# Gated phase: gate column folded into the hop products with a new PSUM bank map; one-matmul output bias; ScalarE stage order in the first two dense phases

A Trainium2 kernel in raw Bass, reviewed for correctness before it was run.

## The reference

~~~python
import numpy as np
import jax
import jax.numpy as jnp
def _softmax(x, axis=-1):
    return jax.nn.softmax(x, axis=axis)
def _gelu(x):
    return jax.nn.gelu(x, approximate=True)
def _silu(x):
    return jax.nn.silu(x)
def _sigmoid(x):
    return jax.nn.sigmoid(x)
def _layernorm(x, axis=-1, eps=1e-05):
    m = jnp.mean(x, axis=axis, keepdims=True)
    v = jnp.var(x, axis=axis, keepdims=True)
    return (x - m) / jnp.sqrt(v + eps)
def _scatter_add(tgt, idx, src, axis=0):
    return tgt.at[idx].add(src)
def _segment_sum(src, seg, n):
    return jax.ops.segment_sum(src, seg, n)
kernel_name = 'mk_gnn_resnorm_d2_gnn_r32_39159b'
def setup_inputs(seed: int=0):
    np.random.seed(seed)
    _w = jnp.asarray
    def _rec_inputs():
        import jax
        import jax.numpy as jnp
        _gk = jax.random.key(seed)
        x = -0.000202 + 1 * jax.random.normal(jax.random.fold_in(_gk, 1), (50000, 128), jnp.float32)
        src = jax.random.randint(jax.random.fold_in(_gk, 2), (25000,), 0, 50000, jnp.int32)
        dst = jnp.minimum((50000 * jax.random.uniform(jax.random.fold_in(_gk, 3), (25000,)) ** 2.0).astype(jnp.int32), 49999)
        _o = jnp.argsort(dst, stable=True)
        src = src[_o]
        dst = dst[_o]
        edge_weight = jax.random.uniform(jax.random.fold_in(_gk, 12), (25000,), jnp.float32, 0.0, 0.999998)
        return (x, src, dst, edge_weight)
    x, src, dst, edge_weight = _rec_inputs()
    def _L0_gnn_setup():
        import jax, jax.numpy as jnp
        import numpy as np
        N_NODES = 50000
        N_EDGES = 25000
        NODE_DIM = 128
        HIDDEN = 128
        N_LAYERS = 2
        EPS = 1e-05
        def _layer_norm(h, gamma, beta):
            mu = jnp.mean(h, axis=-1, keepdims=True)
            var = jnp.mean(jnp.square(h - mu), axis=-1, keepdims=True)
            return (h - mu) * jax.lax.rsqrt(var + EPS) * gamma + beta
        key = jax.random.key(seed)
        ks = jax.random.split(key, 12)
        s = 0.05
        x = jax.random.normal(ks[0], (N_NODES, NODE_DIM), jnp.float32)
        edge_index = jax.random.randint(ks[1], (2, N_EDGES), 0, N_NODES, dtype=jnp.int64)
        W_enc = jax.random.normal(ks[2], (HIDDEN, NODE_DIM), jnp.float32) * s
        b_enc = jnp.zeros((HIDDEN,), jnp.float32)
        Wm1 = jax.random.normal(ks[3], (N_LAYERS, HIDDEN, 2 * HIDDEN), jnp.float32) * s
        bm1 = jnp.zeros((N_LAYERS, HIDDEN), jnp.float32)
        Wm2 = jax.random.normal(ks[4], (N_LAYERS, HIDDEN, HIDDEN), jnp.float32) * s
        bm2 = jnp.zeros((N_LAYERS, HIDDEN), jnp.float32)
        Wu = jax.random.normal(ks[5], (N_LAYERS, HIDDEN, 2 * HIDDEN), jnp.float32) * s
        bu = jnp.zeros((N_LAYERS, HIDDEN), jnp.float32)
        gamma = jnp.ones((N_LAYERS, HIDDEN), jnp.float32)
        beta = jnp.zeros((N_LAYERS, HIDDEN), jnp.float32)
        W_out = jax.random.normal(ks[6], (HIDDEN, HIDDEN), jnp.float32) * s
        b_out = jnp.zeros((HIDDEN,), jnp.float32)
        return {'x': x, 'edge_index': edge_index, 'W_enc': W_enc, 'b_enc': b_enc, 'Wm1': Wm1, 'bm1': bm1, 'Wm2': Wm2, 'bm2': bm2, 'Wu': Wu, 'bu': bu, 'gamma': gamma, 'beta': beta, 'W_out': W_out, 'b_out': b_out}
    _L0_gnn_all = _L0_gnn_setup()
    _L0_gnn_in = {k: v for k, v in _L0_gnn_all.items() if k in ('W_enc', 'b_enc', 'Wm1', 'bm1', 'Wm2', 'bm2', 'Wu', 'bu', 'gamma', 'beta', 'W_out', 'b_out')}
    del _L0_gnn_all
    def _L1_gnn_setup():
        import jax, jax.numpy as jnp
        import numpy as np
        N = 3125
        E = 31250
        F_IN = 128
        F_OUT = 64
        NHOP = 2
        def _xavier(k, shape, gain=1.414):
            fan_in, fan_out = shape
            std = gain * np.sqrt(2.0 / (fan_in + fan_out))
            return (jax.random.normal(k, shape) * std).astype(jnp.float32)
        def _spmm(row, col, val, v, n):
            return jax.ops.segment_sum(val[:, None] * v[col], row, num_segments=n)
        def _adaptive_enc(y, fc, bf):
            g = jax.nn.sigmoid(y @ fc + bf)
            return jnp.where(y < 0, 0.0, y) + g * jnp.where(y > 0, 0.0, y)
        key = jax.random.key(seed)
        ks = jax.random.split(key, 8)
        x = jax.random.normal(ks[0], (N, F_IN), jnp.float32)
        edge_index = jax.random.randint(ks[1], (2, E), 0, N)
        edge_attr = jax.random.uniform(ks[2], (E,), jnp.float32)
        W0 = _xavier(ks[3], (F_IN, F_OUT))
        W1 = _xavier(ks[4], (F_IN, F_OUT))
        b0 = jnp.zeros((F_OUT,), jnp.float32)
        b1 = jnp.zeros((F_OUT,), jnp.float32)
        fc0 = _xavier(ks[5], (F_OUT, 1))
        fc1 = _xavier(ks[6], (F_OUT, 1))
        bf0 = jnp.zeros((1,), jnp.float32)
        bf1 = jnp.zeros((1,), jnp.float32)
        return dict(x=x, edge_index=edge_index, edge_attr=edge_attr, W0=W0, b0=b0, W1=W1, b1=b1, fc0=fc0, bf0=bf0, fc1=fc1, bf1=bf1)
    _L1_gnn_all = _L1_gnn_setup()
    _L1_gnn_in = {k: v for k, v in _L1_gnn_all.items() if k in ('W0', 'b0', 'W1', 'b1', 'fc0', 'bf0', 'fc1', 'bf1')}
    del _L1_gnn_all
    return {'x': x, 'src': src, 'dst': dst, 'edge_weight': edge_weight, 'L0_gnn_W_enc': _L0_gnn_in['W_enc'], 'L0_gnn_b_enc': _L0_gnn_in['b_enc'], 'L0_gnn_Wm1': _L0_gnn_in['Wm1'], 'L0_gnn_bm1': _L0_gnn_in['bm1'], 'L0_gnn_Wm2': _L0_gnn_in['Wm2'], 'L0_gnn_bm2': _L0_gnn_in['bm2'], 'L0_gnn_Wu': _L0_gnn_in['Wu'], 'L0_gnn_bu': _L0_gnn_in['bu'], 'L0_gnn_gamma': _L0_gnn_in['gamma'], 'L0_gnn_beta': _L0_gnn_in['beta'], 'L0_gnn_W_out': _L0_gnn_in['W_out'], 'L0_gnn_b_out': _L0_gnn_in['b_out'], 'L1_gnn_W0': _L1_gnn_in['W0'], 'L1_gnn_b0': _L1_gnn_in['b0'], 'L1_gnn_W1': _L1_gnn_in['W1'], 'L1_gnn_b1': _L1_gnn_in['b1'], 'L1_gnn_fc0': _L1_gnn_in['fc0'], 'L1_gnn_bf0': _L1_gnn_in['bf0'], 'L1_gnn_fc1': _L1_gnn_in['fc1'], 'L1_gnn_bf1': _L1_gnn_in['bf1']}
def reference(x, src, dst, edge_weight, L0_gnn_W_enc, L0_gnn_b_enc, L0_gnn_Wm1, L0_gnn_bm1, L0_gnn_Wm2, L0_gnn_bm2, L0_gnn_Wu, L0_gnn_bu, L0_gnn_gamma, L0_gnn_beta, L0_gnn_W_out, L0_gnn_b_out, L1_gnn_W0, L1_gnn_b0, L1_gnn_W1, L1_gnn_b1, L1_gnn_fc0, L1_gnn_bf0, L1_gnn_fc1, L1_gnn_bf1):
    import jax
    import jax.numpy as jnp
    def _L0_gnn_ref(x, edge_index, W_enc, b_enc, Wm1, bm1, Wm2, bm2, Wu, bu, gamma, beta, W_out, b_out):
        import jax, jax.numpy as jnp
        import numpy as np
        N_NODES = 50000
        N_EDGES = 25000
        NODE_DIM = 128
        HIDDEN = 128
        N_LAYERS = 2
        EPS = 1e-05
        def _layer_norm(h, gamma, beta):
            mu = jnp.mean(h, axis=-1, keepdims=True)
            var = jnp.mean(jnp.square(h - mu), axis=-1, keepdims=True)
            return (h - mu) * jax.lax.rsqrt(var + EPS) * gamma + beta
        row, col = (edge_index[0], edge_index[1])
        h = x @ W_enc.T + b_enc
        for l in range(N_LAYERS):
            m = jnp.concatenate([h[row], h[col]], axis=-1)
            m = jax.nn.relu(m @ Wm1[l].T + bm1[l])
            m = m @ Wm2[l].T + bm2[l]
            agg = jax.ops.segment_sum(m, col, num_segments=N_NODES)
            upd = jnp.concatenate([h, agg], axis=-1) @ Wu[l].T + bu[l]
            h = _layer_norm(h + upd, gamma[l], beta[l])
        return h @ W_out.T + b_out
    def _L1_gnn_ref(x, edge_index, edge_attr, W0, b0, W1, b1, fc0, bf0, fc1, bf1):
        import jax, jax.numpy as jnp
        import numpy as np
        N = 3125
        E = 31250
        F_IN = 128
        F_OUT = 64
        NHOP = 2
        def _xavier(k, shape, gain=1.414):
            fan_in, fan_out = shape
            std = gain * np.sqrt(2.0 / (fan_in + fan_out))
            return (jax.random.normal(k, shape) * std).astype(jnp.float32)
        def _spmm(row, col, val, v, n):
            return jax.ops.segment_sum(val[:, None] * v[col], row, num_segments=n)
        def _adaptive_enc(y, fc, bf):
            g = jax.nn.sigmoid(y @ fc + bf)
            return jnp.where(y < 0, 0.0, y) + g * jnp.where(y > 0, 0.0, y)
        n = x.shape[0]
        row, col = (edge_index[0], edge_index[1])
        ones = jnp.ones((n, 1), x.dtype)
        params = [(W0, b0, fc0, bf0), (W1, b1, fc1, bf1)]
        outs = []
        for hop in range(NHOP):
            W, b, fc, bf = params[hop]
            h = x @ W
            agg, deg = (h, ones)
            for _ in range(hop + 1):
                agg = _spmm(row, col, edge_attr, agg, n)
                deg = _spmm(row, col, edge_attr, deg, n)
            safe_deg = jnp.where(deg > 0, deg, 1.0)
            y = jnp.where(deg > 0, agg / safe_deg, 0.0)
            y = y + b
            outs.append(_adaptive_enc(y, fc, bf))
        return jnp.concatenate(outs, axis=1)
    edge_index = jnp.stack([src, dst])
    x = _layernorm(x + _L0_gnn_ref(x, edge_index, L0_gnn_W_enc, L0_gnn_b_enc, L0_gnn_Wm1, L0_gnn_bm1, L0_gnn_Wm2, L0_gnn_bm2, L0_gnn_Wu, L0_gnn_bu, L0_gnn_gamma, L0_gnn_beta, L0_gnn_W_out, L0_gnn_b_out), axis=-1)
    x = _layernorm(x + _L1_gnn_ref(x, edge_index, edge_weight, L1_gnn_W0, L1_gnn_b0, L1_gnn_W1, L1_gnn_b1, L1_gnn_fc0, L1_gnn_bf0, L1_gnn_fc1, L1_gnn_bf1), axis=-1)
    return x
_drawn_inputs = setup_inputs
def setup_inputs(seed=0):
    import zlib
    import numpy as np
    out = dict(_drawn_inputs(seed))
    spreads = {'L0_gnn_b_enc': (0.0, 0.1),
     'L0_gnn_bm1': (0.0, 0.37),
     'L0_gnn_bm2': (0.0, 0.1),
     'L0_gnn_bu': (0.0, 0.1),
     'L0_gnn_gamma': (1.0, 0.2),
     'L0_gnn_beta': (0.0, 0.1),
     'L0_gnn_b_out': (0.0, 0.1),
     'L1_gnn_b0': (0.0, 0.1),
     'L1_gnn_b1': (0.0, 0.1)}
    factors = {}
    for name, (base, spread) in spreads.items():
        noise = np.random.default_rng([zlib.crc32(name.encode()), seed]).standard_normal(out[name].shape)
        drawn = base * np.exp(spread * noise) if base else spread * noise
        out[name] = jnp.asarray(drawn.astype(out[name].dtype))
    for name, factor in factors.items():
        out[name] = (out[name] * factor).astype(out[name].dtype)
    return out
~~~

## The kernel before

This version passed the check below.

Parts that the change does not touch are left out, as marked.

~~~python
from contextlib import ExitStack
import concourse.bass as bass
from concourse import mybir
F32 = mybir.dt.float32
BF16 = mybir.dt.bfloat16
I32 = mybir.dt.int32
ALU = mybir.AluOpType
ACT = mybir.ActivationFunctionType
AX = mybir.AxisListType
P = 128
D = 128
W = D + 1
EPS = 1e-5
BATCH = 7
SKIP = 1 << 17
DIGIT = 256
QUAD = 4
RING = 4
def graph_kernel(nc, x, src, dst, edge_weight, W_enc, b_enc, Wm1, bm1, Wm2, bm2, Wu, bu, gamma, beta,
                 W_out, b_out, W0, b0, W1, b1, fc0, bf0, fc1, bf1, out):
    N = x.shape[0]
    E = src.shape[0]
    T = -(-E // (P * 2 * BATCH)) * 2 * BATCH
    IT = T // (2 * BATCH)
    FULL = E // T
    REST = E - FULL * T
    HEAD = N + 1
    TAIL = HEAD + P
    ZROWS = 16
    TR = -(-(TAIL + P) // (P * ZROWS)) * P * ZROWS
    ZDMAS = TR // (P * ZROWS)
    ROWS = QUAD * P
    UNITS = -(-N // ROWS)
    LAST = N - ROWS
    assert T < DIGIT and N < DIGIT * DIGIT
    with ExitStack() as ctx:
        def sb(name, shape, dt=F32):
            return ctx.enter_context(nc.sbuf_tensor(name, shape, dt))
        def sem(name):
            return ctx.enter_context(nc.semaphore(name))
        def dram(name, shape):
            return nc.dram_tensor(name, shape, F32, kind="Internal").ap()
# ... lines 43 to 48 left out
        by_src = dram("by_src", [P * T, 4])
        ident = sb("ident", [P, P])
        ones = sb("ones", [P, P])
        before = sb("before", [P, P])
        upto = sb("upto", [P, P])
        ident_b = sb("ident_b", [P, P], BF16)
        ones_b = sb("ones_b", [P, P], BF16)
        before_b = sb("before_b", [P, P], BF16)
        notbefore_b = sb("notbefore_b", [P, P], BF16)
        digits_i = sb("digits_i", [P, DIGIT], I32)
        digits_b = sb("digits_b", [P, DIGIT], BF16)
        part_i = sb("part_i", [P, 1], I32)
        head_row = sb("head_row", [P, 1])
        tail_row = sb("tail_row", [P, 1])
        eps = sb("eps", [P, 1])
        zeros = sb("zeros", [P, ZROWS * W])
        nat = sb("nat", [P, 12, D])
        wT = sb("wT", [P, 9, D])
        gates = sb("gates", [P, 2, 64])
        cols = sb("cols", [P, 7])
        rows = sb("rows", [P, 7, D])
        bfs = sb("bfs", [P, 2])
        resid = sb("resid", [P, 2, D])
        scaleL = sb("scaleL", [P, 2, D])
        colsB = sb("colsB", [P, 5, D])
        ww = sb("ww", [P, 16, D])
        bias5 = sb("bias5", [5, 2, QUAD, D])
        raw = sb("raw", [P, 2, T], I32)
        raw_w = sb("raw_w", [P, T])
        edges = sb("edges", [P, T, 4])
        keyf = sb("keyf", [P, T])
        digit_i = sb("digit_i", [P, T], I32)
        digit_f = sb("digit_f", [P, T])
        tmp1 = sb("tmp1", [P, T])
# ... lines 83 to 104 left out
        base_b = sb("base_b", [P, 2, DIGIT], BF16)
        junk = sb("junk", [P, DIGIT])
        rank = sb("rank", [P, 2, BATCH])
        rank_i = sb("rank_i", [P, 3, BATCH], I32)
# ... lines 109 to 122 left out
        rin = sb("rin", [P, RING, QUAD, W])
        res = sb("res", [P, RING, QUAD, D])
        aT = sb("aT", [P, 2, 2, QUAD, P])
        cntT = sb("cntT", [5, 2, P])
        stats = sb("stats", [P, 2, RING, QUAD, 6])
        mv = sb("mv", [P, 2, RING, QUAD, 2])
        sd = sb("sd", [P, 2, RING, QUAD])
        rstd = sb("rstd", [P, 2, RING, QUAD])
        shift = sb("shift", [P, RING, QUAD])
        n2 = sb("n2", [P, 2, QUAD, D])
        n2T = sb("n2T", [P, 2, QUAD, P])
        vout = sb("vout", [P, RING, QUAD, D])
        dg = sb("dg", [P, RING, 4, QUAD, 2])
        yy = sb("yy", [P, RING, 2, QUAD, D])
        tt = sb("tt", [P, RING, 3, QUAD, 2])
        wfc = sb("wfc", [P, 2])
        cfc = sb("cfc", [P, 2])
        b3f = sb("b3f", [1, 3, D])
        b3b = sb("b3b", [1, 3, QUAD, D], BF16)
        ps = ctx.enter_context(nc.psum_tensor("ps", [P, 8, 512], F32))
        s_load = sem("s_load")
        s_edge = sem("s_edge")
        s_fill = sem("s_fill")
        s_zero = sem("s_zero")
        s_zero2 = sem("s_zero2")
        s_c0 = sem("s_c0")
        s_const = sem("s_const")
        s_wt = sem("s_wt")
        s_wte = sem("s_wte")
        s_wd = sem("s_wd")
        s_wm = sem("s_wm")
        s_wme = sem("s_wme")
        s_wdone = sem("s_wdone")
        s_dve = sem("s_dve")
# ... lines 157 to 164 left out
        LOADS = 24
        def flat(v, n):
            return v.rearrange("(a n) -> a n", a=1).to_broadcast([P, n])
        class SortPass:
            def __init__(self, name):
# ... lines 170 to 183 left out
        s_whole = sem("s_whole")
        counts = ps[:, 7, 0:DIGIT]
        next_total = ps[:, 7, DIGIT:2 * DIGIT]
        def digits(dve, target, shift):
            link(dve, dve.tensor_copy(digit_i[:, :], edges[:, :, 0]))
# ... lines 189 to 203 left out
        def totals_tensor(pe, ph):
            for h in range(2):
                pe.matmul(ps[:, 7, :], ones_b[:, :], zeros_b[:, :], start=(h == 0), stop=False,
                          skip_group_check=True).then_inc(ph.used1, 1)
            with pe.Fori(0, IT) as i:
                for h in range(2):
# ... lines 210 to 214 left out
            pe.matmul(counts, ones_b[:, :], zeros_b[:, 0:DIGIT], start=False, stop=False,
                      skip_group_check=True).then_inc(ph.total, 1)
        def bases_vector(dve, ph, total):
            dve.wait_ge(ph.total, 1)
# ... lines 219 to 237 left out
        def ranks_vector(dve, ph, i, h, first, low):
# ... lines 239 to 251 left out
            if low:
# ... lines 253 to 262 left out
                dve.scalar_tensor_tensor(out=positions[:, bass.ds(t, BATCH)], in0=rank_f[:, 1, :], scalar=float(T),
                                         in1=rank_f[:, 0, :], op0=ALU.mult, op1=ALU.add).then_inc(ph.placed, 1)
            else:
                dve.tensor_copy(positions[:, bass.ds(t, BATCH)], rank[:, h, :]).then_inc(ph.placed, 1)
        def ranks_tensor(pe, ph, i, h, low):
            pe.wait_ge(ph.hot2, i * 2 + h + 1)
            for j in range(BATCH):
                pe.matmul(counts, before_b[:, :], hot[:, h, j, :], start=False, stop=False,
                          skip_group_check=True).then_inc(ph.prefix, 1)
                pe.wait_ge(ph.ranked, i * (2 * BATCH) + h * BATCH + j + 1)
                last = pe.matmul(counts, notbefore_b[:, :], hot[:, h, j, :], start=False, stop=False,
# ... lines 274 to 281 left out
        def sort_pool(pool, ph, target):
            pool.wait_ge(ph.placed, 2 * IT)
            def batch(i, h, first):
# ... lines 285 to 292 left out
                for j in range(BATCH):
                    pool.indirect_dma_start(
                        target, bass.IndirectOffsetOnAxis(ap=pos[:, h, j:j + 1], axis=0), load4[:, h, j, :],
                        None, bounds_check=P * T - 1, oob_is_err=False).then_inc(ph.sent[h], 16)
            batch(0, 0, True)
            batch(0, 1, True)
# ... lines 299 to 307 left out
        def prep_vector(dve, es, turn):
# ... lines 309 to 320 left out
            for b in range(2):
                dve.tensor_scalar(merge_d[:, b, :], ident[:, :], es.hk[:, b:b + 1], None,
                                  ALU.mult).then_inc(prep_diag, 1)
            dve.wait_ge(prep_keys, turn + 1)
            for a in range(2):
                for b in range(2):
# ... lines 327 to 329 left out
                    dve.tensor_tensor(merge_f[:, 2 * a + b, :], es.eq[:, 2 * a + b, :], earlier[:, :],
                                      ALU.mult).then_inc(prep_masked, 1)
            dve.wait_ge(prep_count, turn + 1)
            link(dve, dve.tensor_scalar(merge_w[:, :], ps[:, 6, 2 * P:2 * P + 2], 0.0, float(SKIP), ALU.is_gt, ALU.mult))
# ... lines 334 to 365 left out
        def edge_pool(pool, ph):
# ... lines 367 to 378 left out
            def scatter(n, h):
                pool.wait_ge(ph.summed, n + 1)
                own_wait(pool)
                for j in range(BATCH):
                    pool.indirect_dma_start(
                        ph.table, bass.IndirectOffsetOnAxis(ap=st_sca[:, h, j:j + 1], axis=0), run[:, h, j, :],
                        None, bounds_check=TR - 1, oob_is_err=False).then_inc(ph.sent[h], 16)
            gather(0, 0, True)
            gather(0, 1, True)
# ... lines 388 to 397 left out
            for b in range(2):
                pool.indirect_dma_start(
                    ph.table, bass.IndirectOffsetOnAxis(ap=es.widx[:, b:b + 1], axis=0), merged[:, b, :],
                    None, bounds_check=TR - 1, oob_is_err=False).then_inc(ph.stored, 16)
        def edge_tensor(pe, ph):
            es = ph.es
# ... lines 404 to 466 left out
        def edge_vector(dve, ph):
# ... lines 468 to 470 left out
            def batch(i, h, first, ahead):
                t = i * (2 * BATCH) + h * BATCH
                if ph.layer is not None:
# ... lines 474 to 476 left out
                    dve.tensor_tensor(pre[:, :, :], mixed, ww[:, 7 * ph.layer + 2, :].unsqueeze(1)
                                      .to_broadcast([P, BATCH, D]), ALU.add).then_inc(ph.added, 1)
                dve.wait_ge(ph.messages, i * 2 + h + 1)
                dve.wait_ge(ph.gat[h], i * (16 * ph.n) + 16 * ph.n)
# ... lines 481 to 520 left out
        class Unit:
# ... lines 522 to 528 left out
            def after(self, n):
                return self.looped or self.u >= n
        def in_step(eng, stages):
            depth = max(offset for offset, _ in stages)
            first = -(-depth // RING) + 1
# ... lines 534 to 548 left out
        USES = [len(range(r, UNITS, RING)) for r in range(RING)]
        class DensePhase:
# ... lines 551 to 592 left out
            def x_ready(self, t):
                return (t.round + 1) * 16 + self.x_before * USES[t.slot]
            def res_stored(self, t):
                return t.round * 16 + 16 * (self.turn - 1) * USES[t.slot]
        d1 = DensePhase(1, (x, xin, D), (msg_sum, rin, W), n1_table, 0, False, False)
        d2 = DensePhase(2, (n1_table, hin, D), (msg_sum, rin, W), x1_table, 1, (x, xin), False)
        d3 = DensePhase(3, (hop1, hin, W), (hop2, rin, W), out, None, (x1_table, xin), True)
        def node_rows(tab, base, c):
            return tab[bass.ds(base, ROWS), 0:c].rearrange("(p j) c -> p j c", j=QUAD)
        def dense_sync(sp, ph):
            def load(t):
# ... lines 604 to 623 left out
                sp.dma_start(node_rows(ph.target, t.base, D), res[:, t.slot, :, :]).then_inc(s_res[t.slot], 16)
            if ph.turn == 1:
                in_step(sp, [(0, load), (7, store)])
            elif ph.turn == 2:
                in_step(sp, [(0, load), (5, load_x), (11, store)])
            else:
                in_step(sp, [(0, load), (4, load_x), (12, store)])
            for r in range(RING):
                sp.wait_ge(s_res[r], 16 * ph.turn * USES[r])
        def quad(bank):
            return ps[:, bank, :].rearrange("p (j e) -> p j e", j=QUAD)
        def turn_quad(pe, bank, tile):
            for j in range(QUAD):
                last = pe.transpose(quad(bank)[:, j, :], tile[:, j, 0:D], ident[:, :])
            return last
        def gate_bank(t):
            return (2, 7)[t.par]
        def product_bank(ph, t):
            return 3 + (t.par if ph.turn == 2 else t.slot)
        def dense_tensor(pe, ph):
            def transposes(t):
                pe.wait_ge(s_ab[t.slot], ph.ab_ready(t))
                if t.after(1):
                    pe.wait_ge(ph.copied, t.u * (2 if ph.gated else 3))
                turn_quad(pe, 0, ph.a[1][:, t.slot]).then_inc(ph.turned, 1)
                last = turn_quad(pe, 1, ph.b[1][:, t.slot])
                if not ph.gated:
                    last = pe.transpose(ps[0:QUAD, 2, 0:P], rin[:, t.slot, :, D], ident[:, :])
                last.then_inc(ph.turned, 1)
            def products(t):
                pe.wait_ge(ph.copied, t.u * 3 + 3)
                keep = 2 if ph.turn == 2 else RING
                if t.after(keep):
                    pe.wait_ge(ph.norm, t.u - keep + 1)
                acc = ps[:, product_bank(ph, t), :]
                for j in range(QUAD):
                    pe.matmul(acc[:, j * P:(j + 1) * P], aT[:, t.par, 0, j, :], ww[:, 7 * ph.layer + 3, :],
                              start=(j == 0), stop=False, skip_group_check=True)
                    pe.matmul(acc[:, j * P:(j + 1) * P], aT[:, t.par, 1, j, :], ww[:, 7 * ph.layer + 5, :],
                              start=False, stop=False, skip_group_check=True)
                pe.matmul(acc, cntT[0:5, t.par, :], bias5[:, ph.layer, :, :], start=False, stop=True,
                          skip_group_check=True).then_inc(ph.mixed, 1)
            def gated_products(t):
                pe.wait_ge(ph.copied, t.u * 2 + 2)
                if t.after(2):
                    pe.wait_ge(ph.gate, t.u - 1)
                for j in range(QUAD):
                    for g in range(2):
                        pe.matmul(ps[:, product_bank(ph, t), j * P + 64 * g:j * P + 64 * (g + 1)],
                                  aT[:, t.par, g, j, :], gates[:, g, :], start=True, stop=True)
                        col = 2 * j + g
                        last = pe.matmul(ps[:, gate_bank(t), col:col + 1], aT[:, t.par, g, j, :], wfc[:, g:g + 1],
                                         start=True, stop=True)
                last.then_inc(ph.mixed, 1)
            def transposes2(t):
                pe.wait_ge(ph.norm, t.u + 1)
                if t.after(1):
                    pe.wait_ge(ph.copied2, t.u)
                turn_quad(pe, 5, n2[:, t.par]).then_inc(ph.turned2, 1)
            def products2(t):
                pe.wait_ge(ph.copied2, t.u + 1)
                if t.after(2):
                    pe.wait_ge(ph.added, t.u - 1)
                acc = ps[:, 6 + t.par, :]
                for k in range(3):
                    pe.matmul(acc, ones_b[0:1, :], b3b[:, k, :, :], start=(k == 0), stop=False,
                              skip_group_check=True)
                for j in range(QUAD):
                    last = pe.matmul(acc[:, j * P:(j + 1) * P], n2T[:, t.par, j, :], ww[:, 14, :],
                                     start=False, stop=(j == QUAD - 1), skip_group_check=True)
                last.then_inc(ph.mixed2, 1)
            if ph.turn == 1:
                in_step(pe, [(0, transposes), (1, products)])
            elif ph.turn == 2:
                in_step(pe, [(0, transposes), (1, products), (4, transposes2), (5, products2)])
            else:
                in_step(pe, [(0, transposes), (1, gated_products)])
        def dense_scalar(act, ph):
            def copies(t):
                for g in range(2):
                    act.wait_ge(ph.turned, t.u * 2 + g + 1)
                    if g == 0 and t.after(2):
                        act.wait_ge(ph.mixed, t.u - 1)
                    act.activation(aT[:, t.par, g, :, :], quad(g), ACT.Copy).then_inc(ph.copied, 1)
                if not ph.gated:
                    act.activation(cntT[0:QUAD, t.par, :], ps[0:QUAD, 2, 0:P], ACT.Copy).then_inc(ph.copied, 1)
            def deviation(t):
                act.wait_ge(ph.var, t.u + 1)
                act.activation(sd[:, 0, t.slot, :], mv[:, 0, t.slot, :, 1], ACT.Sqrt,
                               bias=eps[:, 0:1]).then_inc(ph.std, 1)
            def copies2(t):
                act.wait_ge(ph.turned2, t.u + 1)
                if t.after(2):
                    act.wait_ge(ph.mixed2, t.u - 1)
                act.activation(n2T[:, t.par, :, :], quad(5), ACT.Copy).then_inc(ph.copied2, 1)
            def first_norm(t):
                if ph.turn == 1:
                    if t.after(RING):
                        act.wait_ge(s_res[t.slot], ph.res_stored(t))
                    target = res[:, t.slot]
                else:
                    if t.after(2):
                        act.wait_ge(ph.turned2, t.u - 1)
                    target = n2[:, t.par]
                act.wait_ge(ph.shifted, t.u + 1)
                for j in range(QUAD):
                    last = act.activation(target[:, j, :], quad(product_bank(ph, t))[:, j, :], ACT.Identity,
                                          bias=shift[:, t.slot, j:j + 1], scale=rstd[:, 0, t.slot, j:j + 1])
                last.then_inc(ph.norm, 1)
            def open_gates(t):
                if t.par == 0:
                    return
                act.wait_ge(ph.gate, t.u + 1)
                for slot in (t.slot - 1, t.slot):
                    act.activation(tt[:, slot, 1, :, :], tt[:, slot, 0, :, :], ACT.Sigmoid).then_inc(ph.gate_open, 1)
            def clip(t):
                act.wait_ge(ph.biased, t.u + 1)
                act.activation(yy[:, t.slot, 0], yy[:, t.slot, 1], ACT.Relu).then_inc(ph.clipped, 1)
            def deviation2(t):
                act.wait_ge(ph.var2, t.u + 1)
                act.activation(sd[:, 1, t.slot, :], mv[:, 1, t.slot, :, 1], ACT.Sqrt,
                               bias=eps[:, 0:1]).then_inc(ph.std2, 1)
            def deviations2(t):
                if t.par == 0:
                    return
                act.wait_ge(ph.var2, t.u + 1)
                for slot in (t.slot - 1, t.slot):
                    act.activation(sd[:, 1, slot, :], mv[:, 1, slot, :, 1], ACT.Sqrt,
                                   bias=eps[:, 0:1]).then_inc(ph.std2, 1)
            if ph.turn == 1:
                in_step(act, [(0, copies), (2, deviation), (3, first_norm)])
            elif ph.turn == 2:
                in_step(act, [(0, copies), (3, first_norm), (2, deviation), (4, copies2), (6, deviation2)])
            else:
                in_step(act, [(0, copies), (3, open_gates), (4, clip), (7, deviations2)])
        def dense_vector(dve, ph):
            def moments(k, t, value, s_stats, s_var):
                for j in range(QUAD):
                    last = dve.bn_stats(stats[:, k, t.slot, j, :], value[:, j, :])
                last.then_inc(s_stats, 1)
                dve.wait_ge(s_stats, t.u + 1)
                own_wait(dve)
                for j in range(QUAD):
                    last = dve.bn_aggr(mv[:, k, t.slot, j, :], stats[:, k, t.slot, j, :])
                last.then_inc(s_var, 1)
            def first_moments(t):
                dve.wait_ge(ph.mixed, t.u + 1)
                moments(0, t, quad(product_bank(ph, t)), ph.stats, ph.var)
            def first_scales(t):
                dve.wait_ge(ph.std, t.u + 1)
                dve.reciprocal(rstd[:, 0, t.slot, :], sd[:, 0, t.slot, :]).then_inc(ph.recip, 1)
                dve.wait_ge(ph.recip, t.u + 1)
                dve.scalar_tensor_tensor(out=shift[:, t.slot, :], in0=mv[:, 0, t.slot, :, 0], scalar=-1.0,
                                         in1=rstd[:, 0, t.slot, :], op0=ALU.mult, op1=ALU.mult)\
                   .then_inc(ph.shifted, 1)
            def residual(t):
                dve.wait_ge(s_x[t.slot], ph.x_ready(t))
                dve.wait_ge(ph.mixed2, t.u + 1)
                if t.after(RING):
                    dve.wait_ge(ph.done, t.u - RING + 1)
                dve.tensor_tensor(vout[:, t.slot, :, :], quad(6 + t.par), xin[:, t.slot, :, :],
                                  ALU.add).then_inc(ph.added, 1)
                dve.wait_ge(ph.added, t.u + 1)
                moments(1, t, vout[:, t.slot], ph.stats2, ph.var2)
            def last_norm(t):
# ... lines 789 to 793 left out
                for j in range(QUAD):
                    last = dve.tensor_scalar(res[:, t.slot, j, :], vout[:, t.slot, j, :], mv[:, 1, t.slot, j, 0:1],
                                             rstd[:, 1, t.slot, j:j + 1], ALU.subtract, ALU.mult)
                last.then_inc(ph.done, 1)
            TINY = 1.1754944e-38
            def degrees(t):
                dve.wait_ge(s_ab[t.slot], ph.ab_ready(t))
                deg = dg[:, t.slot]
                for g, tile in enumerate((hin, rin)):
                    last = dve.tensor_scalar(deg[:, 0, :, g], tile[:, t.slot, :, D], TINY, None, ALU.max)
                last.then_inc(ph.deg_chain, 1)
                dve.wait_ge(ph.deg_chain, t.u * 2 + 1)
                dve.reciprocal(deg[:, 1], deg[:, 0]).then_inc(ph.deg_chain, 1)
                dve.wait_ge(ph.deg_chain, t.u * 2 + 2)
                dve.scalar_tensor_tensor(out=deg[:, 2], in0=deg[:, 0], scalar=TINY, in1=deg[:, 1], op0=ALU.is_gt,
                                         op1=ALU.mult).then_inc(ph.degrees, 1)
            def halves(v):
                return v.rearrange("p j (g c) -> p (j g) c", g=2)
            def each(v):
                return v.rearrange("p j g -> p (j g)").unsqueeze(2).to_broadcast([P, 2 * QUAD, 64])
            def hops(t):
                dve.wait_ge(ph.degrees, t.u + 1)
                dve.wait_ge(ph.mixed, t.u + 1)
                if t.after(RING):
                    dve.wait_ge(ph.summed, t.u - RING + 1)
                dve.tensor_tensor(halves(yy[:, t.slot, 0]),
                                  ps[:, product_bank(ph, t), :].rearrange("p (m c) -> p m c", c=64),
                                  each(dg[:, t.slot, 2]), ALU.mult).then_inc(ph.scaled, 1)
                dve.tensor_tensor(tt[:, t.slot, 2].rearrange("p j g -> p (j g)"),
                                  ps[:, gate_bank(t), 0:2 * QUAD],
                                  dg[:, t.slot, 2].rearrange("p j g -> p (j g)"), ALU.mult)\
                   .then_inc(ph.gate_chain, 1)
                dve.wait_ge(ph.gate_chain, t.u + 1)
                dve.tensor_tensor(tt[:, t.slot, 0], tt[:, t.slot, 2],
                                  cfc[:, :].unsqueeze(1).to_broadcast([P, QUAD, 2]), ALU.add).then_inc(ph.gate, 1)
            def gate_negative(t):
                dve.wait_ge(ph.clipped, t.u + 1)
                dve.wait_ge(ph.gate_open, t.u + 1)
                dve.scalar_tensor_tensor(out=halves(yy[:, t.slot, 1]), in0=halves(yy[:, t.slot, 1]), scalar=0.0,
                                         in1=each(tt[:, t.slot, 1]), op0=ALU.min, op1=ALU.mult)\
                   .then_inc(ph.joined, 1)
            def join(t):
                dve.wait_ge(ph.joined, t.u + 1)
                dve.wait_ge(ph.added, t.u + 1)
                if t.after(RING):
                    dve.wait_ge(ph.done, t.u - RING + 1)
                dve.tensor_tensor(vout[:, t.slot], yy[:, t.slot, 0], yy[:, t.slot, 1], ALU.add)\
                   .then_inc(ph.summed, 1)
                dve.wait_ge(ph.summed, t.u + 1)
                moments(1, t, vout[:, t.slot], ph.stats2, ph.var2)
            if ph.turn == 1:
                in_step(dve, [(3, first_scales), (2, first_moments)])
            elif ph.turn == 2:
                in_step(dve, [(3, first_scales), (2, first_moments), (7, last_norm), (6, residual)])
            else:
                in_step(dve, [(6, join), (0, degrees), (2, hops), (5, gate_negative), (9, last_norm)])
        def dense_pool(pool, ph):
            def bias(t):
                pool.wait_ge(ph.scaled, t.u + 1)
                own_wait(pool)
                pool.tensor_tensor(yy[:, t.slot, 1], yy[:, t.slot, 0],
                                   rows[:, 5, :].unsqueeze(1).to_broadcast([P, QUAD, D]),
                                   ALU.add).then_inc(ph.biased, 1)
            def add_x(t):
                pool.wait_ge(s_x[t.slot], ph.x_ready(t))
                own_wait(pool)
                pool.wait_ge(ph.clipped, t.u + 1)
                own_wait(pool)
                pool.tensor_tensor(yy[:, t.slot, 0], yy[:, t.slot, 0], xin[:, t.slot], ALU.add)\
                    .then_inc(ph.added, 1)
            in_step(pool, [(3, bias), (5, add_x)])
        zeros_b = sb("zeros_b", [P, 2 * DIGIT], BF16)
        e0 = EdgePhase(0, by_dst_set, msg_sum, [(x, 0, D), (x, 1, D)], 0, low_pass)
        e1 = EdgePhase(1, by_dst_set, msg_sum, [(n1_table, 0, D), (n1_table, 1, D)], 1, high_pass)
        e2 = EdgePhase(2, by_src_set, hop1, [(x1_table, 1, D)], None, None)
        e3 = EdgePhase(3, by_src_set, hop2, [(hop1, 1, W)], None, None)
        block = ctx.enter_context(nc.Block())
        @block.sync
        def _(sp):
            sp.wait_ge(s_fill, 4)
            for t, s in ((raw[:, 0, :], src), (raw[:, 1, :], dst), (raw_w[:, :], edge_weight)):
                sp.dma_start(t[0:FULL, :], s[0:FULL * T].rearrange("(p t) -> p t", t=T)).then_inc(s_edge, 16)
                sp.dma_start(t[FULL:FULL + 1, 0:REST], s[FULL * T:E].rearrange("(a t) -> a t", a=1))\
                  .then_inc(s_edge, 16)
            n = 0
            for t, s in ((nat[:, 0, :], W_enc), (nat[:, 9, :], W_out),
                         (nat[:, 10:12, :], Wm2.rearrange("l o k -> o l k")),
                         (nat[:, 1:5, :].rearrange("p (l a) k -> p l (a k)", l=2), Wm1.rearrange("l o k -> o l k")),
                         (nat[:, 5:9, :].rearrange("p (l a) k -> p l (a k)", l=2), Wu.rearrange("l o k -> o l k")),
                         (gates[:, 0, :], W0), (gates[:, 1, :], W1),
                         (cols[:, 0:1], b_enc.rearrange("(p a) -> p a", a=1)),
                         (cols[:, 1:2], gamma[0, :].rearrange("(p a) -> p a", a=1)),
                         (cols[:, 2:3], gamma[1, :].rearrange("(p a) -> p a", a=1)),
                         (cols[:, 3:4], beta[0, :].rearrange("(p a) -> p a", a=1)),
                         (cols[:, 4:5], beta[1, :].rearrange("(p a) -> p a", a=1)),
                         (cols[:, 5:6], bm2[0, :].rearrange("(p a) -> p a", a=1)),
                         (cols[:, 6:7], bm2[1, :].rearrange("(p a) -> p a", a=1)),
                         (rows[:, 0, :], flat(bm1[0, :], D)), (rows[:, 1, :], flat(bm1[1, :], D)),
                         (rows[:, 2, :], flat(bu[0, :], D)), (rows[:, 3, :], flat(bu[1, :], D)),
                         (rows[:, 4, :], flat(b_out, D)),
                         (rows[:, 5, 0:64], flat(b0, 64)), (rows[:, 5, 64:D], flat(b1, 64)),
                         (rows[:, 6, 0:64], flat(fc0.rearrange("a b -> (a b)"), 64)),
                         (rows[:, 6, 64:D], flat(fc1.rearrange("a b -> (a b)"), 64)),
                         (bfs[:, 0:1], flat(bf0, 1)), (bfs[:, 1:2], flat(bf1, 1))):
                sp.dma_start(t, s).then_inc(s_load, 16)
# ... lines 899 to 922 left out
        def _(pool):
            pool.memset(ident[:, :], 0.0).then_inc(s_c0, 1)
            pool.memset(ones[:, :], 1.0).then_inc(s_c0, 1)
            pool.iota(digits_i[:, :], pattern=[[1, DIGIT]], base=0, channel_multiplier=0).then_inc(s_const, 1)
            pool.iota(part_i[:, :], pattern=[[1, 1]], base=0, channel_multiplier=1).then_inc(s_const, 1)
            pool.wait_ge(s_c0, 2)
            pool.affine_select(out=ident[:, :], in_=ident[:, :], compare_op=ALU.not_equal, fill=1.0,
                               base=0, pattern=[[-1, P]], channel_multiplier=1).then_inc(s_const, 1)
            pool.affine_select(out=before[:, :], in_=ones[:, :], compare_op=ALU.is_gt, fill=0.0,
# ... lines 932 to 1003 left out
        def _(dve):
# ... lines 1005 to 1010 left out
            link(dve, dve.tensor_copy(edges[:, :, 0], raw[:, 0, :]))
            link(dve, dve.tensor_scalar(edges[:, :, 1], raw[:, 1, :], float(N - 1), None, ALU.min))
            link(dve, dve.tensor_copy(edges[:, :, 2], raw_w[:, :]))
            for k in range(2):
                link(dve, dve.tensor_scalar(by_dst_set.gat[:, k, :], raw[:, k, :], float(N - 1), None, ALU.min))
            for h in range(2):
                stage_gather(dve, e0, 0, h)
# ... lines 1018 to 1020 left out
            dve.wait_ge(s_const, 5)
            dve.tensor_copy(ident_b[:, :], ident[:, :])
            dve.tensor_copy(ones_b[:, :], ones[:, :])
            dve.tensor_copy(before_b[:, :], before[:, :])
            link(dve, dve.tensor_tensor(notbefore_b[:, :], ones[:, :], before[:, :], ALU.subtract))
            dve.tensor_copy(digits_b[:, :], digits_i[:, :])
            dve.tensor_scalar(head_row[:, :], part_i[:, :], float(HEAD), None, ALU.add)
            link(dve, dve.tensor_scalar(tail_row[:, :], part_i[:, :], float(TAIL), None, ALU.add))
            dve.wait_ge(s_load, 16 * (LOADS + 1))
            for k, c in enumerate((0, 3, 4, 5, 6)):
                dve.tensor_scalar(colsB[:, k, :], ones[:, :], cols[:, c:c + 1], None, ALU.mult)
            for k in range(2):
                dve.tensor_scalar(scaleL[:, k, :], ident[:, :], cols[:, 1 + k:2 + k], None, ALU.mult)
            dve.wait_ge(s_wte, 1)
            for l in range(2):
                last = dve.tensor_tensor(resid[:, l, :], ident[:, :], wT[:, 4 + 2 * l, :], ALU.add)
            last.then_inc(s_wd, 1)
            dve.wait_ge(s_wme, 1)
            for k, r in ((2, 0), (9, 1), (4, 2), (11, 3), (15, 4)):
                link(dve, dve.tensor_tensor(ww[:, k, :], ww[:, k, :], rows[:, r, :], ALU.add))
            for l in range(2):
                link(dve, dve.tensor_tensor(bias5[:, l, :, :], ident[0:5, 0:QUAD].unsqueeze(2)
                                            .to_broadcast([5, QUAD, D]),
                                            ww[0:5, 7 * l + 6, :].unsqueeze(1).to_broadcast([5, QUAD, D]), ALU.mult))
                link(dve, dve.scalar_tensor_tensor(
                    out=bias5[:, l, :, :], in0=ww[0:5, 7 * l + 4, :].unsqueeze(1).to_broadcast([5, QUAD, D]),
                    scalar=ident[0:5, QUAD:QUAD + 1], in1=bias5[:, l, :, :], op0=ALU.mult, op1=ALU.add))
            for g in range(2):
                half = slice(64 * g, 64 * (g + 1))
                link(dve, dve.tensor_tensor_reduce(junk[:, 0:64], gates[:, g, :], rows[:, 6, half], 1.0, 0.0,
                                                   ALU.mult, ALU.add, wfc[:, g:g + 1]))
                link(dve, dve.tensor_tensor_reduce(junk[:, 0:64], rows[:, 5, half], rows[:, 6, half], 1.0, 0.0,
                                                   ALU.mult, ALU.add, cfc[:, g:g + 1]))
            link(dve, dve.tensor_tensor(cfc[:, :], cfc[:, :], bfs[:, :], ALU.add))
            link(dve, dve.tensor_copy(b3f[:, 0, :], ww[0:1, 15, :]))
            for k in range(3):
                link(dve, dve.tensor_copy(b3b[:, k, :, :], b3f[:, k, :].unsqueeze(1).to_broadcast([1, QUAD, D])))
                if k < 2:
                    link(dve, dve.tensor_tensor(b3f[:, k + 1, :], b3f[:, k, :], b3b[:, k, 0, :], ALU.subtract))
            dve.sem_inc(s_wdone, 1)
            link(dve, dve.tensor_copy(keyf[:, :], raw[:, 1, :]))
            prep_vector(dve, by_dst_set, 0)
            digits(dve, digit_next, 8)
            digits(dve, digit_f, 0)
            totals_vector(dve, low_pass)
            bases_vector(dve, low_pass, counts)
            edge_vector(dve, e0)
            bases_vector(dve, high_pass, next_total)
            dense_vector(dve, d1)
            dve.wait_ge(low_pass.loaded, 16)
            digits(dve, digit_f, 8)
            edge_vector(dve, e1)
            dense_vector(dve, d2)
            dve.wait_ge(high_pass.loaded, 16)
# ... lines 1075 to 1081 left out
_INS = ["x", "src", "dst", "edge_weight", "L0_gnn_W_enc", "L0_gnn_b_enc", "L0_gnn_Wm1", "L0_gnn_bm1",
# ... lines 1083 to 1085 left out
_OUTS = [((50000, 128), "float32")]
def kernel(**inputs):
# ... lines 1088 to 1093 left out
    for name in _INS:
        a = _np.ascontiguousarray(inputs[name])
        arrays[f"in_{name}_dram"] = a
        args.append(nc.dram_tensor(f"in_{name}_dram", a.shape, _mybir.dt.from_np(a.dtype), kind="ExternalInput").ap())
    for i, (shape, dtype) in enumerate(_OUTS):
        dt = _mybir.dt.from_np(_np.dtype(dtype))
        args.append(nc.dram_tensor(f"out_{i}_dram", shape, dt, kind="ExternalOutput").ap())
    graph_kernel(nc, *args)
    r = _run(nc, [arrays], core_ids=[0])
    got = tuple(r.results[0][f"out_{i}_dram"] for i in range(len(_OUTS)))
    return got[0]
~~~

## The change

The change cuts TensorE instructions in the dense phases. Each hop's weight matrix gains a 65th column holding `W @ fc`, so one matmul yields both the 64 hop features and the gate logit, and the hop results move to banks 2 to 5. The three bf16 pieces of the output bias are placed on three partitions, so a single K=3 matmul replaces three K=1 matmuls. ScalarE also takes `first_norm` ahead of `copies` in each step, to release product banks sooner.

~~~diff
--- before.py
+++ after.py
@@ -63,9 +63,9 @@
         eps = sb("eps", [P, 1])
         zeros = sb("zeros", [P, ZROWS * W])
         nat = sb("nat", [P, 12, D])
         wT = sb("wT", [P, 9, D])
-        gates = sb("gates", [P, 2, 64])
+        gates = sb("gates", [P, 2, 65])
         cols = sb("cols", [P, 7])
         rows = sb("rows", [P, 7, D])
         bfs = sb("bfs", [P, 2])
         resid = sb("resid", [P, 2, D])
@@ -134,12 +134,12 @@
         vout = sb("vout", [P, RING, QUAD, D])
         dg = sb("dg", [P, RING, 4, QUAD, 2])
         yy = sb("yy", [P, RING, 2, QUAD, D])
         tt = sb("tt", [P, RING, 3, QUAD, 2])
-        wfc = sb("wfc", [P, 2])
         cfc = sb("cfc", [P, 2])
-        b3f = sb("b3f", [1, 3, D])
-        b3b = sb("b3b", [1, 3, QUAD, D], BF16)
+        b3f = sb("b3f", [3, 4, D])
+        b3b = sb("b3b", [3, 4, D], BF16)
+        b3q = sb("b3q", [3, QUAD, D], BF16)
         ps = ctx.enter_context(nc.psum_tensor("ps", [P, 8, 512], F32))
         s_load = sem("s_load")
         s_edge = sem("s_edge")
         s_fill = sem("s_fill")
@@ -635,10 +635,10 @@
         def turn_quad(pe, bank, tile):
             for j in range(QUAD):
                 last = pe.transpose(quad(bank)[:, j, :], tile[:, j, 0:D], ident[:, :])
             return last
-        def gate_bank(t):
-            return (2, 7)[t.par]
+        def hop_bank(t, g):
+            return ps[:, 2 + 2 * t.par + g, 0:65 * QUAD].rearrange("p (j c) -> p j c", j=QUAD)
         def product_bank(ph, t):
             return 3 + (t.par if ph.turn == 2 else t.slot)
         def dense_tensor(pe, ph):
             def transposes(t):
@@ -668,12 +668,9 @@
                 if t.after(2):
                     pe.wait_ge(ph.gate, t.u - 1)
                 for j in range(QUAD):
                     for g in range(2):
-                        pe.matmul(ps[:, product_bank(ph, t), j * P + 64 * g:j * P + 64 * (g + 1)],
-                                  aT[:, t.par, g, j, :], gates[:, g, :], start=True, stop=True)
-                        col = 2 * j + g
-                        last = pe.matmul(ps[:, gate_bank(t), col:col + 1], aT[:, t.par, g, j, :], wfc[:, g:g + 1],
+                        last = pe.matmul(hop_bank(t, g)[:, j, :], aT[:, t.par, g, j, :], gates[:, g, :],
                                          start=True, stop=True)
                 last.then_inc(ph.mixed, 1)
             def transposes2(t):
                 pe.wait_ge(ph.norm, t.u + 1)
@@ -684,11 +681,9 @@
                 pe.wait_ge(ph.copied2, t.u + 1)
                 if t.after(2):
                     pe.wait_ge(ph.added, t.u - 1)
                 acc = ps[:, 6 + t.par, :]
-                for k in range(3):
-                    pe.matmul(acc, ones_b[0:1, :], b3b[:, k, :, :], start=(k == 0), stop=False,
-                              skip_group_check=True)
+                pe.matmul(acc, ones_b[0:3, :], b3q[:, :, :], start=True, stop=False, skip_group_check=True)
                 for j in range(QUAD):
                     last = pe.matmul(acc[:, j * P:(j + 1) * P], n2T[:, t.par, j, :], ww[:, 14, :],
                                      start=False, stop=(j == QUAD - 1), skip_group_check=True)
                 last.then_inc(ph.mixed2, 1)
@@ -750,11 +745,11 @@
                 for slot in (t.slot - 1, t.slot):
                     act.activation(sd[:, 1, slot, :], mv[:, 1, slot, :, 1], ACT.Sqrt,
                                    bias=eps[:, 0:1]).then_inc(ph.std2, 1)
             if ph.turn == 1:
-                in_step(act, [(0, copies), (2, deviation), (3, first_norm)])
+                in_step(act, [(3, first_norm), (0, copies), (2, deviation)])
             elif ph.turn == 2:
-                in_step(act, [(0, copies), (3, first_norm), (2, deviation), (4, copies2), (6, deviation2)])
+                in_step(act, [(3, first_norm), (0, copies), (2, deviation), (4, copies2), (6, deviation2)])
             else:
                 in_step(act, [(0, copies), (3, open_gates), (4, clip), (7, deviations2)])
         def dense_vector(dve, ph):
             def moments(k, t, value, s_stats, s_var):
@@ -815,14 +810,16 @@
                 dve.wait_ge(ph.degrees, t.u + 1)
                 dve.wait_ge(ph.mixed, t.u + 1)
                 if t.after(RING):
                     dve.wait_ge(ph.summed, t.u - RING + 1)
-                dve.tensor_tensor(halves(yy[:, t.slot, 0]),
-                                  ps[:, product_bank(ph, t), :].rearrange("p (m c) -> p m c", c=64),
-                                  each(dg[:, t.slot, 2]), ALU.mult).then_inc(ph.scaled, 1)
-                dve.tensor_tensor(tt[:, t.slot, 2].rearrange("p j g -> p (j g)"),
-                                  ps[:, gate_bank(t), 0:2 * QUAD],
-                                  dg[:, t.slot, 2].rearrange("p j g -> p (j g)"), ALU.mult)\
+                both = ps[:, 2 + 2 * t.par:4 + 2 * t.par, 0:65 * QUAD].rearrange("p g (j c) -> p g j c", j=QUAD)
+                for g in range(2):
+                    last = dve.tensor_tensor(yy[:, t.slot, 0, :, 64 * g:64 * (g + 1)], both[:, g, :, 0:64],
+                                             dg[:, t.slot, 2, :, g].unsqueeze(2).to_broadcast([P, QUAD, 64]),
+                                             ALU.mult)
+                last.then_inc(ph.scaled, 1)
+                dve.tensor_tensor(tt[:, t.slot, 2].rearrange("p j g -> p g j"), both[:, :, :, 64],
+                                  dg[:, t.slot, 2].rearrange("p j g -> p g j"), ALU.mult)\
                    .then_inc(ph.gate_chain, 1)
                 dve.wait_ge(ph.gate_chain, t.u + 1)
                 dve.tensor_tensor(tt[:, t.slot, 0], tt[:, t.slot, 2],
                                   cfc[:, :].unsqueeze(1).to_broadcast([P, QUAD, 2]), ALU.add).then_inc(ph.gate, 1)
@@ -879,9 +876,9 @@
             for t, s in ((nat[:, 0, :], W_enc), (nat[:, 9, :], W_out),
                          (nat[:, 10:12, :], Wm2.rearrange("l o k -> o l k")),
                          (nat[:, 1:5, :].rearrange("p (l a) k -> p l (a k)", l=2), Wm1.rearrange("l o k -> o l k")),
                          (nat[:, 5:9, :].rearrange("p (l a) k -> p l (a k)", l=2), Wu.rearrange("l o k -> o l k")),
-                         (gates[:, 0, :], W0), (gates[:, 1, :], W1),
+                         (gates[:, 0, 0:64], W0), (gates[:, 1, 0:64], W1),
                          (cols[:, 0:1], b_enc.rearrange("(p a) -> p a", a=1)),
                          (cols[:, 1:2], gamma[0, :].rearrange("(p a) -> p a", a=1)),
                          (cols[:, 2:3], gamma[1, :].rearrange("(p a) -> p a", a=1)),
                          (cols[:, 3:4], beta[0, :].rearrange("(p a) -> p a", a=1)),
@@ -1046,18 +1043,23 @@
                     out=bias5[:, l, :, :], in0=ww[0:5, 7 * l + 4, :].unsqueeze(1).to_broadcast([5, QUAD, D]),
                     scalar=ident[0:5, QUAD:QUAD + 1], in1=bias5[:, l, :, :], op0=ALU.mult, op1=ALU.add))
             for g in range(2):
                 half = slice(64 * g, 64 * (g + 1))
-                link(dve, dve.tensor_tensor_reduce(junk[:, 0:64], gates[:, g, :], rows[:, 6, half], 1.0, 0.0,
-                                                   ALU.mult, ALU.add, wfc[:, g:g + 1]))
+                link(dve, dve.tensor_tensor_reduce(junk[:, 0:64], gates[:, g, 0:64], rows[:, 6, half], 1.0, 0.0,
+                                                   ALU.mult, ALU.add, gates[:, g, 64:65]))
                 link(dve, dve.tensor_tensor_reduce(junk[:, 0:64], rows[:, 5, half], rows[:, 6, half], 1.0, 0.0,
                                                    ALU.mult, ALU.add, cfc[:, g:g + 1]))
             link(dve, dve.tensor_tensor(cfc[:, :], cfc[:, :], bfs[:, :], ALU.add))
-            link(dve, dve.tensor_copy(b3f[:, 0, :], ww[0:1, 15, :]))
+            link(dve, dve.tensor_copy(b3f[:, 0, :], ww[0:3, 15, :]))
             for k in range(3):
-                link(dve, dve.tensor_copy(b3b[:, k, :, :], b3f[:, k, :].unsqueeze(1).to_broadcast([1, QUAD, D])))
+                link(dve, dve.tensor_copy(b3b[:, k, :], b3f[:, k, :]))
                 if k < 2:
-                    link(dve, dve.tensor_tensor(b3f[:, k + 1, :], b3f[:, k, :], b3b[:, k, 0, :], ALU.subtract))
+                    link(dve, dve.tensor_tensor(b3f[:, k + 1, :], b3f[:, k, :], b3b[:, k, :], ALU.subtract))
+            link(dve, dve.tensor_scalar(b3b[:, 3, :], b3b[:, 0, :], ident[0:3, 0:1], None, ALU.mult))
+            for k in range(1, 3):
+                link(dve, dve.scalar_tensor_tensor(out=b3b[:, 3, :], in0=b3b[:, k, :], scalar=ident[0:3, k:k + 1],
+                                                   in1=b3b[:, 3, :], op0=ALU.mult, op1=ALU.add))
+            link(dve, dve.tensor_copy(b3q[:, :, :], b3b[:, 3, :].unsqueeze(1).to_broadcast([3, QUAD, D])))
             dve.sem_inc(s_wdone, 1)
             link(dve, dve.tensor_copy(keyf[:, :], raw[:, 1, :]))
             prep_vector(dve, by_dst_set, 0)
             digits(dve, digit_next, 8)
~~~

## The check

The check is the build for the chip, then a run in the instruction-level simulator with its race detector on. The run must end, and the outputs must be finite and agree with the reference within bounds. The ways it can end:

A. it passes
B. a data race: two accesses to the same memory (SBUF, PSUM or DRAM) that nothing orders, a PSUM bank conflict among them
C. a semaphore race: a wait that different increments can meet, or an increment or clear that is not ordered with a wait and can change what the wait sees
D. deadlock or hang: instructions wait on each other for ever, whether the build finds the cycle, the simulator stops, or the run times out
E. NaN or inf turns up in an output or on the way
F. wrong values: finite, but they differ from the reference by more than the check allows
G. a read of memory that was never written or still holds another tile's data, or an access out of bounds
H. the build refuses the kernel: no space, an operand or instruction that the hardware rules do not allow, or a check of the builder such as low-precision accumulation
I. the chip stops the program with an error

## The review, before the run

**Hop banks (largest change).** `hop_bank(t, g)` gives banks 2,3 for even units and 4,5 for odd ones. Each holds 4 × 65 = 260 fp32, or 1040 B, inside one 2 KiB bank. The gated phase's transposes use only banks 0 and 1, because the count transpose into bank 2 is under `if not ph.gated`.

Banks are now reused every two units instead of every four for products. The guard is `if t.after(2): pe.wait_ge(ph.gate, t.u - 1)`, which means unit u-2 has finished its gate. On VectorE that increment comes after both scaling reads and after the `gate_chain` read. All readers of the pair are therefore done before PE overwrites it. While VectorE reads one pair, PE writes the other, so no bank is shared.

**First use after the edge phase.** Bank 5 is now first written at u=1, before any `ph.gate` wait; it used to be u=2. PE reaches u=1 only through `s_ab` and `ph.copied`, so the rows of `hop2` must be loaded first. That load should follow the scatters, which follow VectorE's PSUM reads through `ph.summed`. Parts of this chain are not shown. The old code already relied on it for banks 2, 3, 4 and 7 at u=0 and 1. This place deserves the least trust.

**Start flags.** Each output is a lone `start=True, stop=True` matmul with nothing accumulated. Per the Trainium skill's PSUM page, `first_mm` clears bits and not data, so four such outputs in one bank keep their values. The old bank layout used the same pattern.

**VectorE shapes.** `both` is [128, 2, 4, 65].
- `both[:, g, :, 0:64]` is [128, 4, 64] and matches the `yy` slice and the broadcast `dg`.
- `both[:, :, :, 64]` is [128, 2, 4] and matches the "p g j" views of `tt` and `dg`.
- Each op has one PSUM input. The last read spans two banks, which the skill's advanced-details page allows.
- `scaled` rises once per unit, on the second op of an in-order engine. The code uses the same idiom in `last_norm`.

**`gates`.** DMA fills columns 0:64 and VectorE fills column 64 after the `s_load` wait. The reduction reads 0:64 and writes 64, so nothing overlaps. PE's ordering through `s_wdone` is what `wfc` had. The load count stays at `LOADS + 1`.

**Bias split.** `ww[0:3, 15, :]` is the broadcast bias row: `colsB` repeats one column and `rows[:, 4, :]` is loaded to all partitions, so the three rows are equal. Multiplying by `ident[0:3, k:k+1]` leaves piece k on partition k, exact in bf16. `b3q` is fully written before `sem_inc(s_wdone, 1)`. The K=3 matmul starts the bank and the fp32 matmuls accumulate on it, as before. Column 3 of `b3f` is never written and never read.

**ScalarE order.** Phase 2, step s:
- `first_norm(s-3)` needs `shifted(s-3)`, which needs `deviation(s-3)` from ScalarE step s-1.
- It also needs `turned2(s-5)` from PE step s-1.
- PE step s-1 runs `products(s-2)` first, which needs `copied(s-2)` from ScalarE step s-2 and `norm(s-4)`, the first item of ScalarE step s-1.

No path leads back to step s, so there is no cycle.

Phase 1: `first_norm(u)` waits for `store(u-4)` at sync step u+3. That store needs `norm(u-4)`, which is long done, and the load ahead of it should wait only on older units. `deviation(u)` still precedes `first_norm(u)`, and reuse of `mv`, `sd`, `shift` and `rstd` stays ordered. Counts do not change.

**Space and operands.** `b3f`, `b3b` and `b3q` take 4096 B per partition against 4608 B. `gates` gains the 8 B that `wfc` gave up. All fp32 offsets, such as 260 B, are 4-byte aligned. Start partitions are all 0.

**Numerics.** Sums and precisions are as before.

Chances: A 0.89, B 0.04, C 0.01, D 0.02, E 0.005, F 0.015, G 0.005, H 0.01, I 0.005.
Forecast: A.

## The result

The version passed the check.

## Which parts matter

Each of these was run through the same check:

- the change without its part at lines 67 to 67 (from `gates = sb("gates", [P, 2, 64])`) of the kernel before: was refused by the build ("AssertionError: matmul output free dimension mismatch: expected 64 (rhs free dimension), but got 65 /   line 695, in dense_tensor: in_step(pe, [(0, transposes), (1, gated_products)]) /   line 540, in in_step: straight(range(first * RING))")

## Why

**One guard now covers both banks of a pair.** In the gated phase `hop_bank(t, g)` puts even units in banks 2 and 3 and odd units in 4 and 5. Four blocks of 65 fp32 take 1040 bytes, so each fits a 2 KiB bank. Products used to rotate over four banks and only the gate columns alternated by parity. Now both alternate.

The unchanged lines `if t.after(2):` and `pe.wait_ge(ph.gate, t.u - 1)` still suffice. They hold unit u back until the gates of units 0 to u-2 are done. In `hops` the `ph.gate` increment sits on the add after `dve.wait_ge(ph.gate_chain, t.u + 1)`. That wait covers the last PSUM read, and both scaling reads stand before it on the same engine. A guard on `ph.scaled` would have left the read of column 64 open to an overwrite (not run).

**Other users of those banks.** Phase 3 transposes write banks 0 and 1. The count transpose into bank 2 stands under `if not ph.gated:`. The hand-over from the preceding edge phase is mostly in lines left out. The passing run had the race detector on, which supports it.

**Start flags.** All four outputs of a bank use `start=True, stop=True`. The Trainium skill's PSUM page says such a start clears status bits over the bank and leaves data alone. Nothing accumulates there, so the blocks keep their values.

**Layout.** The PSUM view is ordered `p g j c`, while `yy`, `tt` and `dg` store j before g. The per-g writes to `64 * g:64 * (g + 1)` put each half in the column range that `halves` later assumes. The `"p j g -> p g j"` views do the same for the logits. Flattening each side in its own order would pair logits with the wrong degrees, if the builder let the two-bank view be flattened at all (not run).

**The 65th column.** DMA fills `gates[:, 0, 0:64]` and `gates[:, 1, 0:64]`. The reduction reads `gates[:, g, 0:64]` and writes `gates[:, g, 64:65]`, ahead of `dve.sem_inc(s_wdone, 1)`. With the width back at 64, the build refused the kernel: "expected 64 (rhs free dimension), but got 65". The declared width and the output block are thus tied, and this mismatch was stopped at the build.

**Bias.** The three bf16 pieces are computed on three partitions. `ident[0:3, k:k+1]` keeps piece k on partition k only, so the K=3 matmul sums each piece once. This needs `ww[0:3, 15, :]` to hold the same row three times. `flat(b_out, D)` and the repeated columns of `colsB` point that way, but the product itself is in lines left out. Wrong rows 1 and 2 would change only the second and third pieces, which are small remainders, so the tolerance check alone may not settle this.

**ScalarE order.** At step s, `first_norm(s-3)` now precedes `copies(s)`. It waits for `ph.shifted`, which VectorE gives in its step s after `deviation(s-3)`, a stage of ScalarE step s-1. In phase 2 it also waits for `transposes2(s-5)`, in PE step s-1. That PE step needs `copies` of unit s-2 and `first_norm(s-4)`, both ahead of `first_norm(s-3)` in ScalarE's code. On these paths nothing needed lies behind the waiter. At offset 2, `first_norm(u)` would stand before `deviation(u)` in the same step and wait for a result that depends on it: a hang (not run).

**Not settled.** Only the width of `gates` was tried alone. No run isolates the bank map, the bias or the stage order, and no timing is shown.

## On a chip

The pass does not show how the chip handles the new VectorE read that spans two banks, `both[:, :, :, 64]`; the Trainium skill's page on advanced engine details says trn2 allows reading several PSUM banks with one instruction. The pass also says nothing of speed, for which no run is shown.

## The review in hindsight

The forecast was right. The step that decided it was reading `wait_ge(ph.gate, t.u - 1)` against the new two-unit reuse of the product banks: "On VectorE that increment comes after both scaling reads and after the `gate_chain` read." The second was tracing the moved `first_norm` to PE step s-1 and finding "No path leads back to step s".

The review also marked the hand-over from the edge phase as resting on lines it could not see.

One sentence is a little too strong. "Sums and precisions are as before" overlooks that the three bias pieces are now added inside one K=3 matmul instead of by three accumulating matmuls, so the order of additions may differ. The pieces and their dtype are the same, and the check passed.

## What to carry to other kernels

When results move to fewer PSUM banks, recompute the reuse distance and check that the existing wait is raised after the last read of every bank in the set, not only of the bank it once guarded. When two results share one matmul, follow the index order from the PSUM view to each consumer, and change operand width and output block together; here the build refused the kernel when the output block was 65 wide and the operand 64. When a stage moves earlier on an in-order engine, list what it waits for, follow each producer's own waits back, and check that none of them reaches a stage now behind it.
